# A change to a kernel

A Trainium2 kernel in raw Bass. Each change is traced through the code before it is run; then its result is given, and at the end why.

## The inputs

From the reference program:

~~~python
kernel_name = 'mk_gps_d1_gnn_r8_a1f707'
~~~

The reference program's inputs, by name, type and shape:

~~~text
x: float32 [1250, 512]
src: int32 [40000]
dst: int32 [40000]
edge_attr_20: float32 [40000, 20]
edge_attr_3: float32 [40000, 3]
edge_weight: float32 [40000]
L0_gnn_W_in2f_s: float32 [128, 128]
L0_gnn_W_in2f_v: float32 [128, 128]
L0_gnn_Wf1: float32 [20, 128]
L0_gnn_bf1: float32 [128]
L0_gnn_Wf2: float32 [128, 768]
L0_gnn_bf2: float32 [768]
L0_gnn_W1_s: float32 [256, 128]
L0_gnn_W1_v: float32 [256, 128]
L0_gnn_W2_s: float32 [128, 128]
L0_gnn_W2_v: float32 [128, 128]
L0_mix_Wq: float32 [512, 512]
L0_mix_bq: float32 [512]
L0_mix_Wk: float32 [512, 512]
L0_mix_bk: float32 [512]
L0_mix_Wv: float32 [512, 512]
L0_mix_bv: float32 [512]
L0_mix_Wo: float32 [512, 512]
L0_mix_bo: float32 [512]
L0_mix_gamma: float32 [512]
L0_mix_beta: float32 [512]
L0_ffn_router_w: float32 [8, 512]
L0_ffn_w_gate: float32 [8, 512, 1024]
L0_ffn_w_up: float32 [8, 512, 1024]
L0_ffn_w_down: float32 [8, 1024, 512]
~~~

## The kernel

This version passes the check below. Parts that the changes do not touch are left out, as marked.

~~~python
from contextlib import ExitStack
import concourse.bass as bass
from concourse import mybir
import numpy as np
F32 = mybir.dt.float32
BF16 = mybir.dt.bfloat16
I32 = mybir.dt.int32
U32 = mybir.dt.uint32
ALU = mybir.AluOpType
ACT = mybir.ActivationFunctionType
AX = mybir.AxisListType
P = 128
N, D = 1250, 512
# ... lines 14 to 27 stand in the diff
NB = NG * TS
assert N <= W * NB
# ... lines 30 to 35 left out
SMAX = (MAXIT + 1) * NS // TS
SCOLS = -(-SMAX // P)
ZB = 3
# ... lines 39 to 44 stand in the diff
GT = P // GR
ZG = -(-(NB + 1) * GT // P)
ZR = NB * GR // P
ZI = ZG + ZR
H = 8
EX, HID = 8, 1024
HM = HID // P
BLK = 128
NBLK = 2 * N // BLK + EX
# ... lines 54 to 56 left out
Y1 = float(np.sqrt(3.0 / (4.0 * np.pi)))
# ... lines 58 to 60 left out
C_ID, C_TRI, C_IOTA = 0, P, 2 * P
# ... lines 62 to 76 stand in the diff
    c[:, C_TRI:C_TRI + P] = np.triu(np.ones((P, P)), 1)
# ... lines 78 to 87 stand in the diff
    pick = c[:, C_PICK:C_REACH].reshape(P, ZI, NB)
    for d in range(ZI):
        b = d * (P // GT) + p // GT if d < ZG else (d - ZG) * (P // GR) + p // GR
        pick[p[b < NB], d, b[b < NB]] = 1.0
        c[:, C_REACH + d] = p % GT * GR if d < ZG else GR - 1 - p % GR
        spare = NT * GT + d * P + p if d < ZG else (NT + ZG * GR + d - ZG) * P + p
        own = p % GT if d < ZG else p % GR
        if d < ZG:
            spare = np.where(b == NB, own, spare)
        c[:, C_SPARE + d], c[:, C_OWN + d] = spare, own - spare
    for b in range(NB):
        c[b, C_SEL + b] = c[P // 2 + b, C_SEL + b] = 1.0
    c[:, C_COL + NB - 1] = c[:, C_COL + NB - 1 + P // 2] = 1.0
    return c
class Chain:
    def __init__(self, eng, sem):
        self.eng, self.sem, self.n = eng, sem, 0
    def __call__(self, ins):
        self.n += 1
        ins.then_inc(self.sem, 1)
        self.eng.wait_ge(self.sem, self.n)
def gps_layer(nc, t, out):
    ctx = ExitStack()
    with ctx:
        def sb(name, shape, dt=F32):
            return ctx.enter_context(nc.sbuf_tensor(name, shape, dt))
        def sem(name):
            return ctx.enter_context(nc.semaphore(name))
        table = nc.dram_tensor("node_table", (N, D), F32, kind="Internal").ap()
        edge_list = nc.dram_tensor("edge_list", ((NT + ZG * GR + ZR) * P, RECW), F32, kind="Internal").ap()
        z_rows = nc.dram_tensor("z_rows", (N, D), F32, kind="Internal").ap()
        slot_token = nc.dram_tensor("slot_token", ((NBLK + 1) * BLK, 1), I32, kind="Internal").ap()
# ... lines 120 to 126 stand in the diff
        mv = sb("mv", [P, NC_, 2])
        rstd = sb("rstd", [P, NC_])
        small = sb("small", [P, 4])
        st_group = sb("st_group", [1, SCOLS * P], I32)
        scratch = sb("scratch", [P, TS * SCOLS * P])
        st_tile = scratch[0:1, :].bitcast(I32).rearrange("p (j s) -> p j s", j=TS)
# ... lines 133 to 147 left out
        load_c = sem("load_c")
# ... lines 149 to 173 stand in the diff
            picked = sbi("picked", [P, ZI, NB])
            tail, tail_r, tail_ok = sbi("tail", [P, ZI]), sbi("tail_r", [P, ZI]), sbi("tail_ok", [P, ZI])
            tail_i, rest_i, zero_at = sbi("tail_i", [P, ZI], I32), sbi("rest_i", [P, ZI], I32), sbi("zero_at", [P, ZI], I32)
# ... lines 177 to 179 left out
            tile0, tile1 = sbi("tile0", [P, NG, TS]), sbi("tile1", [P, NG, TS])
            spread = sbi("spread", [P, TS, NG])
# ... lines 182 to 190 stand in the diff
            eq = sbi("eq", [P, 2, QC, W])
# ... lines 192 to 194 left out
            bf2, brow = ks[:3, 0, :], ks[:3, 1, :]
            xT = sbi("xT", [P, DJ, N])
            xn = sbi("xn", [P, NC_, D])
            wq, wk, wv, wo = (sbi(n, [P, DJ, D]) for n in ("wq", "wk", "wv", "wo"))
            rows = sbi("rows", [P, 5, D])
            bq = sbi("bq", [P, DJ])
            vs = sbi("vs", [P, 2, DJ, P + 2])
            den = sbi("den", [P, 2, H])
# ... lines 203 to 211 stand in the diff
            member_s, cast_s, col_mm, counted, tile_mm, based, diag_s, row_mm = (sem(n_) for n_ in (
# ... lines 213 to 226 stand in the diff
            load_m, zeros_out = sem("load_m"), sem("zero_rows_out")
            k_mm, v_mm, k_biased, v_rows, k_exp, ks_rows, kv_mm, kvb_s = (sem(n_) for n_ in (
# ... lines 229 to 232 left out
            nchain, mchain, achain = sem("norm_chain"), sem("mix_chain"), sem("mix_chain_a")
# ... lines 234 to 240 stand in the diff
            NORM_AT = {8: (0, 1), 9: (2, 3), 10: (4, 5), 11: (6, 7), 12: (8, 9)}
# ... lines 242 to 252 left out
            assert PROJ_END <= NQ
# ... lines 254 to 271 stand in the diff
                        sp.dma_start(bf2[k:k + 1, :], t["bf2"]).then_inc(load_e, 16)
                    sp.dma_start(w_in[:, 0, :], t["L0_gnn_W_in2f_s"]).then_inc(load_w, 16)
                    sp.dma_start(w_in[:, 1, :], t["L0_gnn_W_in2f_v"]).then_inc(load_w, 16)
# ... lines 275 to 277 left out
                    sp.dma_start(w2[:, 0, :], t["L0_gnn_W2_s"]).then_inc(load_w, 16)
                    sp.dma_start(w2[:, 1, :], t["L0_gnn_W2_v"]).then_inc(load_w, 16)
                    sp.dma_start(routw[:], t["routw"]).then_inc(load_w, 16)
                    sp.dma_start(wk[:], t["wk"]).then_inc(load_m, 16)
                    sp.dma_start(wv[:], t["wv"]).then_inc(load_m, 16)
                    for i, n in enumerate(("bk", "bv", "bo", "gamma", "beta")):
                        sp.dma_start(rows[:, i, :], t[n].to_broadcast([P, D])).then_inc(load_m, 16)
# ... lines 285 to 287 left out
                    sp.wait_ge(zeros_made, 1)
# ... lines 289 to 326 stand in the diff
                    pool.wait_ge(zeros_made, 1)
# ... lines 328 to 331 left out
                    for u in range(NQ):
                        if u == 0:
                            pool.wait_ge(placed_cols, 1)
# ... lines 335 to 341 stand in the diff
                                out=edge_list, out_offset=bass.IndirectOffsetOnAxis(ap=place[:n_, c:c + 1].bitcast(U32), axis=0),
# ... lines 343 to 364 stand in the diff
                        if c == 0:
                            pe.wait_ge(pos_read, 2 * NB)
                            pe.wait_ge(tabs_done, 1)
                        if c >= 2:
                            pe.wait_ge(turned_copied, c - 1)
                        for j in range(DJ):
                            src = xn[:CR, c, 0:P] if j == 0 else xn[:CR, c, P + j - 1:D:3]
                            ins = nc.tensor.transpose(bank[c % 2][:, j * CR:(j + 1) * CR], src, const[:CR, C_ID:C_ID + CR])
                        ins.then_inc(pe_s, 1)
                    def table_rows(c):
# ... lines 375 to 384 stand in the diff
                        if c == 0:
# ... lines 386 to 388 left out
                        for j in range(DJ):
                            ins = nc.tensor.matmul(bank[c % 2][:CR, :], xT[:, j, c * CR:(c + 1) * CR], wk[:, j, :],
# ... lines 391 to 402 stand in the diff
                        pe.wait_ge(v_rows, c + 1)
# ... lines 404 to 445 left out
                        ins.then_inc(p_mm, 1)
# ... lines 447 to 460 stand in the diff
                        position(b, b, 0, CC)
# ... lines 462 to 475 stand in the diff
                        if u - 1 in TURN_AT:
# ... lines 477 to 491 left out
                        if u - 1 in PROJ_AT:
# ... lines 493 to 508 stand in the diff
                            act.wait_ge(zeroed, 16 * ZI)
# ... lines 510 to 512 left out
                    def copy_table(c):
# ... lines 514 to 520 stand in the diff
                            act.wait_ge(table_out[c], 16 * (NC_ // 2))
                        else:
                            act.wait_ge(ks_rows, c - 1)
                        nc.scalar.activation(ke[:CR, c % 2, :], kt_[:CR, c % 2, :], ACT.Relu, scale=-1.0).then_inc(achain, 1)
                        act.wait_ge(achain, c + 1)
                        nc.scalar.activation(ke[:CR, c % 2, :], ke[:CR, c % 2, :], ACT.Exp, scale=-1.0).then_inc(k_exp, 1)
# ... lines 527 to 537 left out
                    def copy_o(c):
# ... lines 539 to 543 left out
                        nc.scalar.copy(aoT[:, c % 2, :, :], bank[2][:, 0:DJ * CR].rearrange("p (j n) -> p j n", j=DJ)).then_inc(o_turned, 1)
                    def root(c):
                        r = rstd[:CR, c:c + 1]
                        act.wait_ge(mvar, c + 1)
                        nc.scalar.activation(r, r, ACT.Ln).then_inc(mlog, 1)
                        act.wait_ge(mlog, c + 1)
# ... lines 550 to 569 stand in the diff
                            act.wait_ge(root_ln, 1)
                            nc.scalar.activation(rstd[:CR, :], rstd[:CR, :], ACT.Exp, scale=-0.5).then_inc(root_done, 1)
# ... lines 572 to 584 left out
                def _(dve):
# ... lines 586 to 610 stand in the diff
                                                       ALU.subtract, ALU.max).then_inc(x_read, 1)
                    def position(n_, b, c0, c1):
                        dve.wait_ge(pos_mm, n_ + 1)
# ... lines 614 to 620 stand in the diff
# ... lines 621 to 645 left out
                        nc.vector.tensor_tensor(tb[:, 0:TS, :].rearrange("p j s -> p s j"), t_lo[:], t_hi[:], ALU.mult).then_inc(tabs_s, 1)
                    def keys(c):
# ... lines 648 to 650 left out
                        nc.vector.tensor_tensor(kt_[:CR, c % 2, :], bank[c % 2][:CR, :], rows[:CR, 0, :], ALU.add).then_inc(k_biased, 1)
                    def values(c):
# ... lines 653 to 659 stand in the diff
# ... lines 660 to 706 left out
                    def mixed(c):
                        yy = y[:CR, c % 2, :]
                        dve.wait_ge(mroot, c + 1)
                        mlink(nc.vector.tensor_scalar(yy, yy, mv[:CR, c, 0:1], rstd[:CR, c:c + 1], ALU.subtract, ALU.mult))
# ... lines 711 to 736 stand in the diff
# ... lines 737 to 739 left out
# ... lines 740 to 771 stand in the diff
# ... lines 772 to 799 left out
# ... lines 800 to 807 stand in the diff
# ... lines 808 to 1229 left out
        with ExitStack() as inner:
            def sbi(name, shape, dt=F32):
                return inner.enter_context(nc.sbuf_tensor(name, shape, dt))
# ... lines 1233 to 1241 left out
            with nc.Block() as block:
# ... lines 1243 to 1246 left out
                def _(sp):
                    with sp.Fori(0, EX // 2 - 1) as e2:
                        for u in range(2):
                            end = sp.value_load(starts[0:1, bass.ds(e2 * 2 + (u + 1), 1)], min_val=1, max_val=NBLK)
# ... lines 1251 to 1264 left out
                def _(pe):
# ... lines 1266 to 1273 left out
                    with pe.Fori(0, EX // 2) as e2:
                        for u in range(2):
                            first = pe.value_load(starts[0:1, bass.ds(e2 * 2 + u, 1)], min_val=0, max_val=NBLK)
                            end = pe.value_load(starts[0:1, bass.ds(e2 * 2 + (u + 1), 1)], min_val=1, max_val=NBLK)
# ... lines 1278 to 1360 left out
def kernel(**inputs):
    import concourse.bacc as bacc
# ... lines 1363 to 1386 stand in the diff
        "wq": _by_component(a["L0_mix_Wq"]), "wk": _by_component(a["L0_mix_Wk"]), "wv": _by_component(a["L0_mix_Wv"]),
        "wo": np.ascontiguousarray(a["L0_mix_Wo"].reshape(DJ, P, D).transpose(1, 0, 2)),
        "bq": np.ascontiguousarray(a["L0_mix_bq"].reshape(DJ, P).T),
# ... lines 1390 to 1396 stand in the diff
# ... lines 1397 to 1405 left out
~~~

## The check

Each version is built for the chip and then run in the instruction-level simulator with its race detector on. The run must end, and the outputs must be finite and agree with the reference within bounds. A version can fail by a data race, a semaphore race, a deadlock, NaN or inf, wrong values, a read of memory that it has not written, or a refusal by the build. The simulator fills memory that was never written with NaN and refuses most reads of bytes that still belong to an earlier tile.

## Change 1, to the kernel above

~~~diff
--- before.py
+++ after.py
@@ -14,14 +14,17 @@
 NC_, CR = 10, 125
 DJ = D // P
 E = 40000
-EC = 313
+EP, EC = 125, 320
+assert EP * EC == E
 EF = E // P
 ELAST = E - EF * P
-assert EC == EF + 1 and 0 < ELAST < P
-EM = 320
+EK = EF + 1
+assert 0 < ELAST < P and EK <= EC
 QC = 4
-NQ = -(-EC // QC)
+NQ = -(-EK // QC)
 FG = 4
+GC = FG * QC
+NF = -(-NQ // FG)
 W = 32
 NG = -(-N // P)
 TS = P // W
@@ -39,6 +42,8 @@
 YB = 10
 SC = 16
 R = 20
+REC = 32
+RC, RONE, RY = 20, 21, 24
 RO, RDST, RECW = P, 2 * P, 2 * P + 4
 NT = E // P + 1 + NB + 1
 GR = 16
@@ -62,15 +67,15 @@
 C_REV = C_IOTA + NB
 C_ONE = C_REV + EX
 C_TILE = C_ONE + P
-NCONST = C_TILE + SCOLS
-C_TRI2 = 0
+NKEEP = C_TILE + SCOLS
+C_TRI2 = NKEEP
 C_PICK = C_TRI2 + P
 C_REACH = C_PICK + ZI * NB
 C_SPARE = C_REACH + ZI
 C_OWN = C_SPARE + ZI
 C_SEL = C_OWN + ZI
 C_COL = C_SEL + NB
-NSORT = C_COL + P + NB - 1
+NCONST = C_COL + P + NB - 1
 def constants():
     c = np.zeros((P, NCONST), np.float32)
     c[:, C_ID:C_ID + P] = np.eye(P)
@@ -78,10 +83,7 @@
     c[:, C_IOTA:C_IOTA + NB] = np.arange(NB)
     c[:, C_REV:C_REV + EX] = EX - np.arange(EX)
     c[:, C_ONE:C_ONE + P] = 1.0
-    c[:, C_TILE:] = np.arange(P)[:, None] + P * np.arange(SCOLS)
-    return c
-def sort_constants():
-    c = np.zeros((P, NSORT), np.float32)
+    c[:, C_TILE:NKEEP] = np.arange(P)[:, None] + P * np.arange(SCOLS)
     half = np.triu(np.ones((P // 2, P // 2)), 1)
     c[:P // 2, C_TRI2:C_TRI2 + P // 2] = c[P // 2:, C_TRI2 + P // 2:C_TRI2 + P] = half
     p = np.arange(P)
@@ -120,7 +122,7 @@
         y_rows = nc.dram_tensor("y_rows", (NBLK * BLK, D), F32, kind="Internal").ap()
         psum = ctx.enter_context(nc.psum_tensor("psum", [P, 8 * 512], F32))
         bank = [psum[:, i * 512:(i + 1) * 512] for i in range(8)]
-        const = sb("const", [P, NCONST])
+        const = sb("const", [P, NKEEP])
         ident = const[:, C_ID:C_ID + P]
         xrow = sb("xrow", [P, NC_, D])
         stats = sb("stats", [P, NC_, 6])
@@ -149,25 +151,24 @@
         load_x = sem("load_x")
         load_e = sem("load_e")
         load_s = sem("load_s")
-        load_r = sem("load_r")
         load_f = sem("load_f")
         load_w = sem("load_w")
         with ExitStack() as inner:
             def sbi(name, shape, dt=F32):
                 return inner.enter_context(nc.sbuf_tensor(name, shape, dt))
-            to_i = sbi("to_i", [P, EC], I32)
-            sconst = sbi("sconst", [P, NSORT])
-            at_i = sbi("at_i", [P, EC], I32)
-            at_f = sbi("at_f", [P, EC])
-            bk = sbi("bk", [P, EC], BF16)
-            from_i = sbi("from_i", [P, EC], I32)
-            member_ = sbi("member", [P, NB * EM], BF16)
-            member = member_[:].rearrange("p (b t) -> p b t", b=NB)[:, :, 0:EC]
+            to_i = sbi("to_i", [P, EK], I32)
+            sconst = sbi("sconst", [P, NCONST - NKEEP])
+            at_i = sbi("at_i", [P, EK], I32)
+            at_f = sbi("at_f", [P, EK])
+            bk = sbi("bk", [P, EK], BF16)
+            from_i = sbi("from_i", [P, EK], I32)
+            member_ = sbi("member", [P, NB * EC], BF16)
+            member = member_[:].rearrange("p (b t) -> p b t", b=NB)[:, :, 0:EK]
             cum = to_i[:].bitcast(F32)
             base_i = at_i
-            base = sbi("base", [P, EC], BF16)
-            place_f = sbi("place_f", [P, 2, EC])
-            place = sbi("place", [P, EC], I32)
+            base = sbi("base", [P, EK], BF16)
+            place_f = sbi("place_f", [P, 2, EK])
+            place = sbi("place", [P, EK], I32)
             tri_b, sel_b, col_b = sbi("tri_b", [P, P], BF16), sbi("sel_b", [P, NB], BF16), sbi("col_b", [P, P + NB - 1], BF16)
             cnt_i, nt, off, end = sbi("edges_i", [P, 1], I32), sbi("nt", [P, 1]), sbi("off", [P, 1]), sbi("end", [P, 1])
             diag = sbi("diag", [P // 2, 3, NB])
@@ -182,9 +183,9 @@
             tb = sbi("tb", [P, TS + 1, SCOLS])
             t_lo, t_hi = sbi("t_lo", [P, SCOLS, TS]), sbi("t_hi", [P, SCOLS, TS])
             half = sbi("half", [P, 1])
-            geo = sbi("geo", [P, 6, EC])
-            vec, wgt, rn, rsq = geo[:, 0:3, :], geo[:, 3, :], geo[:, 4, :], geo[:, 5, :]
-            cc = sbi("cc", [P, EC, TS])
+            raw = sbi("raw", [P, 2, GC, REC])
+            rsq, rn, rc = sbi("rsq", [P, GC, 3]), sbi("rn", [P, 2, GC]), sbi("rc", [P, GC])
+            cc = sbi("cc", [P, 2, GC, TS])
             wf1 = sbi("wf1", [P, QC * P])
             fT = sbi("fT", [P, 2, FG, P])
             soft = sbi("soft", [P, 2, QC * P])
@@ -203,9 +204,8 @@
             spare = member_[:].bitcast(F32)
             qT = spare[:, 0:DJ * N].rearrange("p (m n) -> p m n", m=DJ)
             ke = spare[:, DJ * N:DJ * N + 2 * D].rearrange("p (a d) -> p a d", a=2)
-            geo_ = geo[:].rearrange("p a t -> p (a t)")
-            kt_ = geo_[:, 0:2 * D].rearrange("p (a d) -> p a d", a=2)
-            kvb = geo_[:, 2 * D:2 * D + DJ * (P + 2)].rearrange("p (g d) -> p g d", g=DJ)
+            kt_ = sbi("kt_", [P, 2, D])
+            kvb = sbi("kvb", [P, DJ, P + 2])
             zeros = xT[:].rearrange("p m n -> p (m n)")[:, 0:GR * RECW]
             qe, tab, y, ao = ke, ke, ks, kt_
             aoT = vs[:].rearrange("p a g d -> p (a g d)")[:, 0:2 * DJ * CR].rearrange("p (a j n) -> p a j n", a=2, j=DJ)
@@ -213,14 +213,15 @@
                 "member_done", "constants_cast", "counts_mm", "tiles_counted", "tile_starts_mm", "bases_done", "diagonals", "rows_mm"))
             pos_mm, pos_read, placed_cols, zero_idx, zeros_made, zeroed = (sem(n_) for n_ in (
                 "positions_mm", "positions_read", "places_done", "zero_rows_found", "tail_zeros", "tail_zeros_out"))
-            chain_p, sq_done, len_ln, len_root, inv_len, cc_done, half_done = (sem(n_) for n_ in (
-                "unit_vectors", "squares_done", "length_log", "length_root", "inverse_length", "factors_done", "half_done"))
+            raw_in = [sem("edges_in0"), sem("edges_in1")]
+            cleared, wf1_clear, one_done, raw_turned, f_done, sq_done, len_ln, inv_len, cc_done= (sem(n_) for n_ in (
+                "inputs_cleared", "radial_weights_cleared", "ones_column", "edges_turned", "edges_copied",
+                "squares_done", "length_log", "inverse_length", "factors_done"))
             tabs_s, tabs_mm, tabs_done, bias_z = sem("tables_found"), sem("tables_mm"), sem("tables_done"), sem("bias_cleared")
-            q_in = [sem("radial_in0"), sem("radial_in1")]
             quad_mm, quad_exp, capped, quad_ln, x_read, hot_done = (sem(n_) for n_ in (
                 "radial_mm", "radial_exp", "radial_capped", "radial_ln", "records_made", "onehots_done"))
             placed = [sem(f"records_placed{i}") for i in range(3)]
-            chain = sem("sort_chain")
+            chain, gchain = sem("sort_chain"), sem("weights_chain")
             var_ready, root_ln, root_done, mean_s, pe_s = (sem(n_) for n_ in ("var_ready", "norm_log", "norm_root", "norm_done", "turned"))
             turned_copied, table_mm, table_copied, table_out = (
                 sem("turned_copied"), sem("table_mm"), sem("table_copied"), [sem("table_out0"), sem("table_out1")])
@@ -234,7 +235,9 @@
             QS = [(m, n0, nn) for m in range(DJ) for n0, nn in COLS]
             HP = bank[6:8]
             CC, MM = 64, 5
-            RING = 5
+            PB, TQ = (bank[0], bank[1], bank[2], bank[4]), bank[3]
+            TAB = (bank[0], bank[1], bank[2], bank[4], bank[5])
+            RING = len(PB)
             POS_AT = {u: range((u - 1) * 4, u * 4) for u in range(1, 11)}
             STAT_AT = {2: (0, 1), 3: (2, 3), 4: (4, 5), 5: (6, 7), 6: (8, 9)}
             ROOT_AT = 7
@@ -254,18 +257,29 @@
             with nc.Block() as block:
                 @block.sync
                 def _(sp):
-                    sp.dma_start(to_i[:], t["src"]).then_inc(load_s, 16)
-                    sp.dma_start(sconst[:], t["sort_consts"]).then_inc(load_c, 16)
-                    sp.dma_start(const[:], t["consts"]).then_inc(load_c, 16)
-                    sp.dma_start(vec[:], t["vector"]).then_inc(load_r, 16)
-                    sp.dma_start(wgt[:], t["weight"]).then_inc(load_r, 16)
-                    sp.dma_start(wf1[:], t["wf1"]).then_inc(load_f, 16)
-                    def radial(g):
-                        n_ = min(FG, NQ - g * FG)
-                        sp.dma_start(fT[:, g % 2, 0:n_, :], t["radial"][:, g * FG:g * FG + n_, :]).then_inc(q_in[g % 2], 16)
-                    radial(0)
-                    sp.dma_start(from_i[:], t["dst"]).then_inc(load_e, 16)
-                    radial(1)
+                    flat = lambda n: t[n].rearrange("p t -> (p t)")
+                    main = lambda n: flat(n)[0:P * EF].rearrange("(p t) -> p t", t=EF)
+                    last = lambda n: flat(n)[P * EF:E].rearrange("(p t) -> p t", t=1)
+                    rows_ = t["records"].rearrange("p t r -> (p t) r")
+                    sp.dma_start(to_i[:, 0:EF], main("src")).then_inc(load_s, 16)
+                    sp.wait_ge(cleared, 1)
+                    sp.dma_start(to_i[:ELAST, EF:EK], last("src")).then_inc(load_s, 16)
+                    sp.dma_start(sconst[:], t["consts"][:, NKEEP:]).then_inc(load_c, 16)
+                    sp.dma_start(const[:], t["consts"][:, 0:NKEEP]).then_inc(load_c, 16)
+                    def edges(g):
+                        c0, n_ = g * GC, min(GC, EF - g * GC)
+                        sp.dma_start(raw[:, g % 2, 0:n_, :], rows_[0:P * EF, :].rearrange("(p t) r -> p t r", t=EF)[:, c0:c0 + n_, :]).then_inc(raw_in[g % 2], 16)
+                        if c0 + n_ == EF:
+                            sp.dma_start(raw[:ELAST, g % 2, n_, :], rows_[P * EF:E, :]).then_inc(raw_in[g % 2], 16)
+                    sp.wait_ge(cleared, 2)
+                    edges(0)
+                    edges(1)
+                    sp.wait_ge(wf1_clear, 1)
+                    for j in range(QC):
+                        sp.dma_start(wf1[j * W:j * W + R, j * P:(j + 1) * P], t["L0_gnn_Wf1"]).then_inc(load_f, 16)
+                        sp.dma_start(wf1[j * W + RONE:j * W + RONE + 1, j * P:(j + 1) * P], t["bf1"].rearrange("p o -> o p")).then_inc(load_f, 16)
+                    sp.dma_start(from_i[:, 0:EF], main("dst")).then_inc(load_e, 16)
+                    sp.dma_start(from_i[:ELAST, EF:EK], last("dst")).then_inc(load_e, 16)
                     for c in range(NC_):
                         sp.dma_start(xrow[:CR, c, :], t["x"][c * CR:(c + 1) * CR, :]).then_inc(load_x, 16)
                     for k in range(3):
@@ -289,38 +303,25 @@
                     for b in range(MINBLK, NBLK):
                         sp.dma_start(y_rows[b * BLK:(b + 1) * BLK, :], zeros[:, 0:D]).then_inc(zeros_out, 16)
                     for u in range(NQ):
-                        if u % FG == 0 and FG < u + FG < NQ:
-                            g = u // FG + 1
-                            sp.wait_ge(quad_mm, (g - 1) * FG)
-                            radial(g)
+                        if u % FG == 3 and u // FG + 2 < NF:
+                            g = u // FG + 2
+                            sp.wait_ge(raw_turned, g - 1)
+                            sp.wait_ge(cc_done, g - 1)
+                            edges(g)
                         if u - 2 in TURN_AT:
                             c = TURN_AT[u - 2]
                             sp.wait_ge(table_copied, c + 1)
                             sp.dma_start(table[c * CR:(c + 1) * CR, :], tab[:CR, c % 2, :]).then_inc(table_out[c % 2], 16)
-                    sp.wait_ge(load_e, 16 * 4)
+                    sp.wait_ge(load_e, 16 * 5)
                     sp.wait_ge(load_w, 16 * 8)
                     sp.wait_ge(load_m, 16 * 10)
                     for i in range(2):
                         sp.wait_ge(table_out[i], 16 * (NC_ // 2))
                 @block.gpsimd
                 def _(pool):
-                    link = Chain(pool, chain_p)
-                    nc.gpsimd.memset(half[:], 0.5).then_inc(half_done, 1)
+                    nc.gpsimd.memset(half[:], 0.5)
+                    nc.gpsimd.memset(wf1[:], 0.0).then_inc(wf1_clear, 1)
                     nc.gpsimd.memset(zeros, 0.0).then_inc(zeros_made, 1)
-                    pool.wait_ge(load_r, 16 * 2)
-                    link(nc.gpsimd.tensor_tensor(rn[:], vec[:, 0, :], vec[:, 0, :], ALU.mult))
-                    for i in (1, 2):
-                        link(nc.gpsimd.tensor_tensor(rsq[:], vec[:, i, :], vec[:, i, :], ALU.mult))
-                        ins = nc.gpsimd.tensor_tensor(rn[:], rn[:], rsq[:], ALU.add)
-                        if i == 1:
-                            link(ins)
-                    ins.then_inc(sq_done, 1)
-                    nc.gpsimd.tensor_copy(cc[:, :, 0], wgt[:])
-                    pool.wait_ge(inv_len, 1)
-                    link(nc.gpsimd.tensor_tensor(rn[:], rn[:], wgt[:], ALU.mult))
-                    for i in range(3):
-                        ins = nc.gpsimd.tensor_tensor(cc[:, :, 1 + i], vec[:, i, :], rn[:], ALU.mult)
-                    ins.then_inc(cc_done, 1)
                     nc.gpsimd.memset(ones3[:], 1.0)
                     nc.gpsimd.memset(bias3[:], 0.0).then_inc(bias_z, 1)
                     pool.wait_ge(zero_idx, 1)
@@ -335,7 +336,7 @@
                         if u == CC // QC:
                             pool.wait_ge(placed_cols, 2)
                         pool.wait_ge(x_read, u + 1)
-                        for j in range(min(QC, EC - u * QC)):
+                        for j in range(min(QC, EK - u * QC)):
                             c = u * QC + j
                             n_ = P if c < EF else ELAST
                             nc.gpsimd.indirect_dma_start(
@@ -343,22 +344,31 @@
                                 in_=rec[:n_, u % 3, j, :], in_offset=None).then_inc(placed[u % 3], 16)
                     pool.wait_ge(zeroed, 16 * ZI)
                     for i in range(3):
-                        pool.wait_ge(placed[i], 16 * sum(min(QC, EC - u * QC) for u in range(i, NQ, 3)))
+                        pool.wait_ge(placed[i], 16 * sum(min(QC, EK - u * QC) for u in range(i, NQ, 3)))
                 @block.tensor
                 def _(pe):
                     def quad(u):
                         g = u // FG
-                        pe.wait_ge(q_in[g % 2], 16 * (g // 2 + 1))
+                        pe.wait_ge(f_done, g + 1)
+                        k_ = W * min(QC, EK - u * QC)
                         if u == 0:
-                            pe.wait_ge(load_f, 16)
+                            pe.wait_ge(load_f, 16 * 2 * QC)
                         if u >= 2:
                             pe.wait_ge(x_read, u - 1)
-                        nc.tensor.matmul(HP[u % 2][:], fT[:, g % 2, u % FG, :], wf1[:], start=True, stop=True).then_inc(quad_mm, 1)
+                        nc.tensor.matmul(HP[u % 2][:, 0:k_ * P // W], fT[:k_, g % 2, u % FG, :], wf1[:k_, 0:k_ * P // W], start=True, stop=True).then_inc(quad_mm, 1)
+                    def turn_edges(g):
+                        pe.wait_ge(one_done, g + 1)
+                        if g >= 1:
+                            pe.wait_ge(f_done, g)
+                        for i in range(min(FG, NQ - g * FG)):
+                            n_ = min(QC, EK - (g * FG + i) * QC)
+                            ins = nc.tensor.transpose(TQ[:W * n_, i * P:(i + 1) * P], raw[:, g % 2, i * QC:i * QC + n_, :].rearrange("p t r -> p (t r)"), ident)
+                        ins.then_inc(raw_turned, 1)
                     def position(n_, b, c0, c1):
                         if n_ >= RING:
                             pe.wait_ge(pos_read, n_ - RING + 1)
-                        nc.tensor.matmul(bank[n_ % RING][:, 0:c1 - c0], tri_b[:], member[:, b, c0:c1], start=True, stop=False)
-                        nc.tensor.matmul(bank[n_ % RING][:, 0:c1 - c0], sel_b[:, b:b + 1].to_broadcast([P, P]), base[:, c0:c1],
+                        nc.tensor.matmul(PB[n_ % RING][:, 0:c1 - c0], tri_b[:], member[:, b, c0:c1], start=True, stop=False)
+                        nc.tensor.matmul(PB[n_ % RING][:, 0:c1 - c0], sel_b[:, b:b + 1].to_broadcast([P, P]), base[:, c0:c1],
                                          start=False, stop=True).then_inc(pos_mm, 1)
                     def turn_x(c):
                         pe.wait_ge(mean_s, c + 1)
@@ -375,10 +385,10 @@
                         pe.wait_ge(turned_copied, c + 1)
                         if c == 0:
                             pe.wait_ge(load_w, 16 * 8)
-                        if c >= 2:
-                            pe.wait_ge(table_copied, c - 1)
+                        if c >= 1:
+                            pe.wait_ge(table_copied, c)
                         for j in range(DJ):
-                            ins = nc.tensor.matmul(bank[2 + c % 2][:CR, j * P:(j + 1) * P], xT[:, j, c * CR:(c + 1) * CR],
+                            ins = nc.tensor.matmul(bank[2][:CR, j * P:(j + 1) * P], xT[:, j, c * CR:(c + 1) * CR],
                                                    w_in[:, min(j, 1), :], start=True, stop=True)
                         ins.then_inc(table_mm, 1)
                     def keys(c):
@@ -391,12 +401,12 @@
                                                    start=(j == 0), stop=(j == DJ - 1))
                         ins.then_inc(k_mm, 1)
                     def values(c):
-                        if c < 2:
+                        if c == 0:
                             pe.wait_ge(table_copied, NC_)
                         else:
-                            pe.wait_ge(v_rows, c - 1)
+                            pe.wait_ge(v_rows, c)
                         for j in range(DJ):
-                            ins = nc.tensor.matmul(bank[2 + c % 2][:CR, :], xT[:, j, c * CR:(c + 1) * CR], wv[:, j, :],
+                            ins = nc.tensor.matmul(bank[2][:CR, :], xT[:, j, c * CR:(c + 1) * CR], wv[:, j, :],
                                                    start=(j == 0), stop=(j == DJ - 1))
                         ins.then_inc(v_mm, 1)
                     def kv_sums(c):
@@ -447,14 +457,15 @@
                     pe.wait_ge(cast_s, 1)
                     for b in range(NB):
                         pe.wait_ge(member_s, b + 1)
-                        ins = nc.tensor.matmul(bank[MM][:, 0:EC], col_b[:, NB - 1 - b:NB - 1 - b + P], member[:, b, :],
+                        ins = nc.tensor.matmul(bank[MM][:, 0:EK], col_b[:, NB - 1 - b:NB - 1 - b + P], member[:, b, :],
                                                start=(b == 0), stop=(b == NB - 1))
                     ins.then_inc(col_mm, 1)
                     pe.wait_ge(counted, 1)
-                    nc.tensor.matmul(bank[MM][:, 320:321], sconst[:, C_TRI2:C_TRI2 + P], nt[:], start=True, stop=True).then_inc(tile_mm, 1)
+                    nc.tensor.matmul(bank[MM][:, 320:321], sconst[:, C_TRI2 - NKEEP:C_TRI2 - NKEEP + P], nt[:], start=True, stop=True).then_inc(tile_mm, 1)
                     pe.wait_ge(diag_s, 1)
                     nc.tensor.matmul(bank[MM][:, 328:328 + 3 * NB], const[:P // 2, C_ONE:C_ONE + P], diag[:].rearrange("p a b -> p (a b)"),
                                      start=True, stop=True).then_inc(row_mm, 1)
+                    turn_edges(0)
                     quad(0)
                     pe.wait_ge(based, 1)
                     for b in range(NB):
@@ -462,14 +473,16 @@
                     for u in range(NQ):
                         if u:
                             quad(u)
+                        if u % FG == 2 and u // FG + 1 < NF:
+                            turn_edges(u // FG + 1)
                         for b in POS_AT.get(u, ()):
-                            position(NB + b, b, CC, EC)
+                            position(NB + b, b, CC, EK)
                         if u == TABS_AT:
                             pe.wait_ge(tabs_s, 1)
                             pe.wait_ge(pos_read, 2 * NB)
                             for k in range(TS + 1):
                                 for j in range(SCOLS):
-                                    ins = nc.tensor.matmul(bank[k][0:1, j * P:(j + 1) * P], tb[:, k, j:j + 1], ident, start=True, stop=True)
+                                    ins = nc.tensor.matmul(TAB[k][0:1, j * P:(j + 1) * P], tb[:, k, j:j + 1], ident, start=True, stop=True)
                             ins.then_inc(tabs_mm, 1)
                         if u in TURN_AT:
                             turn_x(TURN_AT[u])
@@ -493,16 +506,31 @@
                             project(PROJ_AT[u - 1])
                 @block.scalar
                 def _(act):
+                    def lengths(g):
+                        act.wait_ge(sq_done, g + 1)
+                        nc.scalar.activation(rn[:, g % 2, :], rn[:, g % 2, :], ACT.Ln).then_inc(len_ln, 1)
+                        act.wait_ge(len_ln, g + 1)
+                        nc.scalar.activation(rn[:, g % 2, :], rn[:, g % 2, :], ACT.Exp, scale=-0.5).then_inc(inv_len, 1)
+                    def copy_edges(g):
+                        act.wait_ge(raw_turned, g + 1)
+                        if g >= 2:
+                            act.wait_ge(quad_mm, (g - 1) * FG)
+                        n_ = min(FG, NQ - g * FG)
+                        if g == NF - 1:
+                            nc.scalar.copy(fT[:W, g % 2, n_ - 1, :], TQ[:W, (n_ - 1) * P:n_ * P])
+                            n_ -= 1
+                        nc.scalar.copy(fT[:, g % 2, 0:n_, :], TQ[:, 0:n_ * P].rearrange("p (i e) -> p i e", e=P)).then_inc(f_done, 1)
                     def exponent(u):
+                        n_ = P * min(QC, EK - u * QC)
                         act.wait_ge(quad_mm, u + 1)
                         if u >= 2:
                             act.wait_ge(x_read, u - 1)
-                        nc.scalar.activation(soft[:, u % 2, :], HP[u % 2][:], ACT.Exp).then_inc(quad_exp, 1)
+                        nc.scalar.activation(soft[:, u % 2, 0:n_], HP[u % 2][:, 0:n_], ACT.Exp).then_inc(quad_exp, 1)
                     def logarithm(u):
                         act.wait_ge(capped, u + 1)
                         if u == 0:
-                            act.wait_ge(half_done, 1)
-                        nc.scalar.activation(soft[:, u % 2, :], soft[:, u % 2, :], ACT.Ln, scale=0.5, bias=half[:, 0:1]).then_inc(quad_ln, 1)
+                            act.wait_ge(wf1_clear, 1)
+                        nc.scalar.activation(soft[:, u % 2, 0:P * min(QC, EK - u * QC)], soft[:, u % 2, 0:P * min(QC, EK - u * QC)], ACT.Ln, scale=0.5, bias=half[:, 0:1]).then_inc(quad_ln, 1)
                     def copy_x(c):
                         act.wait_ge(pe_s, c + 1)
                         if c == 0:
@@ -514,7 +542,7 @@
                         act.wait_ge(table_mm, c + 1)
                         if c >= 2:
                             act.wait_ge(table_out[c % 2], 16 * (c // 2))
-                        nc.scalar.mul(tab[:CR, c % 2, :], bank[2 + c % 2][:CR, :], float(P) ** -0.5).then_inc(table_copied, 1)
+                        nc.scalar.mul(tab[:CR, c % 2, :], bank[2][:CR, :], float(P) ** -0.5).then_inc(table_copied, 1)
                     def key_exp(c):
                         act.wait_ge(k_biased, c + 1)
                         if c < 2:
@@ -550,20 +578,20 @@
                         nc.scalar.activation(r, r, ACT.Exp, scale=-0.5).then_inc(mroot, 1)
                     nc.scalar.preload_act_table_set("natural_log_exp_and_others")
                     act.wait_ge(load_c, 16 * 2)
-                    nc.scalar.copy(col_b[:], sconst[:, C_COL:C_COL + P + NB - 1])
+                    nc.scalar.copy(col_b[:], sconst[:, C_COL - NKEEP:C_COL - NKEEP + P + NB - 1])
                     nc.scalar.copy(tri_b[:], const[:, C_TRI:C_TRI + P])
-                    nc.scalar.copy(sel_b[:], sconst[:, C_SEL:C_SEL + NB]).then_inc(cast_s, 1)
-                    act.wait_ge(sq_done, 1)
-                    nc.scalar.activation(rn[:], rn[:], ACT.Ln).then_inc(len_ln, 1)
-                    act.wait_ge(len_ln, 1)
-                    nc.scalar.activation(rn[:], rn[:], ACT.Exp, scale=-0.5).then_inc(len_root, 1)
-                    act.wait_ge(len_root, 1)
-                    nc.scalar.mul(rn[:], rn[:], Y1).then_inc(inv_len, 1)
+                    nc.scalar.copy(sel_b[:], sconst[:, C_SEL - NKEEP:C_SEL - NKEEP + NB]).then_inc(cast_s, 1)
+                    lengths(0)
+                    copy_edges(0)
                     for u in range(NQ + 1):
                         if u < NQ:
                             exponent(u)
                         if u >= 1:
                             logarithm(u - 1)
+                        if u % FG == 1 and u // FG + 1 < NF:
+                            lengths(u // FG + 1)
+                        if u % FG == 2 and u // FG + 1 < NF:
+                            copy_edges(u // FG + 1)
                         if u == ROOT_AT:
                             act.wait_ge(var_ready, 1)
                             nc.scalar.activation(rstd[:CR, :], rstd[:CR, :], ACT.Ln).then_inc(root_ln, 1)
@@ -586,25 +614,47 @@
                     link = Chain(dve, chain)
                     nlink = Chain(dve, nchain)
                     mlink = Chain(dve, mchain)
+                    glink = Chain(dve, gchain)
+                    def weights_a(g):
+                        n_ = min(GC, EK - g * GC)
+                        dve.wait_ge(raw_in[g % 2], 16 * (g // 2 + 1) + (16 if g == NF - 1 else 0))
+                        r = raw[:, g % 2]
+                        nc.vector.memset(r[:, 0:n_, RONE], 1.0).then_inc(one_done, 1)
+                        if g >= 2:
+                            dve.wait_ge(cc_done, g - 1)
+                        glink(nc.vector.tensor_tensor(rsq[:, 0:n_], r[:, 0:n_, RY:RY + 3], r[:, 0:n_, RY:RY + 3], ALU.mult))
+                        nc.vector.tensor_reduce(rn[:, g % 2, 0:n_], rsq[:, 0:n_], AX.X, ALU.add).then_inc(sq_done, 1)
+                    def weights_b(g):
+                        n_ = min(GC, EK - g * GC)
+                        r = raw[:, g % 2, 0:n_]
+                        if g >= 2:
+                            dve.wait_ge(hot_done, (g - 1) * FG)
+                        nc.vector.tensor_copy(cc[:, g % 2, 0:n_, 0], r[:, :, RC])
+                        dve.wait_ge(inv_len, g + 1)
+                        glink(nc.vector.scalar_tensor_tensor(rc[:, 0:n_], rn[:, g % 2, 0:n_], Y1, r[:, :, RC], ALU.mult, ALU.mult))
+                        nc.vector.tensor_tensor(cc[:, g % 2, 0:n_, 1:4], r[:, :, RY:RY + 3], rc[:, 0:n_].unsqueeze(2).to_broadcast([P, n_, 3]),
+                                                ALU.mult).then_inc(cc_done, 1)
                     def cap(u):
                         iota = const[:, C_IOTA:C_IOTA + W].unsqueeze(1)
-                        n_ = min(QC, EC - u * QC)
+                        n_ = min(QC, EK - u * QC)
                         if u >= 2:
                             dve.wait_ge(hot_done, u - 1)
                         nc.vector.tensor_tensor(eq[:, u % 2, 0:n_], iota.to_broadcast([P, n_, W]),
                                                 at_f[:, u * QC:u * QC + n_].unsqueeze(2).to_broadcast([P, n_, W]), ALU.is_equal)
                         dve.wait_ge(quad_exp, u + 1)
-                        nc.vector.tensor_scalar(soft[:, u % 2, :], soft[:, u % 2, :], 1e13, None, ALU.min).then_inc(capped, 1)
+                        nc.vector.tensor_scalar(soft[:, u % 2, 0:n_ * P], soft[:, u % 2, 0:n_ * P], 1e13, None, ALU.min).then_inc(capped, 1)
                     def record(u):
-                        n_ = min(QC, EC - u * QC)
+                        n_ = min(QC, EK - u * QC)
                         if u >= 3:
                             dve.wait_ge(placed[u % 3], 16 * QC * (u // 3))
                         r = rec[:, u % 3, 0:n_]
                         nc.vector.tensor_copy(r[:, :, RDST].bitcast(I32), from_i[:, u * QC:u * QC + n_])
                         dve.wait_ge(capped, u + 1)
+                        if u % FG == 0:
+                            dve.wait_ge(cc_done, u // FG + 1)
                         nc.vector.tensor_tensor(r[:, :, RO:RDST].rearrange("p j (v w) -> p j v w", v=4),
                                                 eq[:, u % 2, 0:n_].unsqueeze(2).to_broadcast([P, n_, 4, W]),
-                                                cc[:, u * QC:u * QC + n_, :].unsqueeze(3).to_broadcast([P, n_, 4, W]), ALU.mult).then_inc(hot_done, 1)
+                                                cc[:, u // FG % 2, u % FG * QC:u % FG * QC + n_, :].unsqueeze(3).to_broadcast([P, n_, 4, W]), ALU.mult).then_inc(hot_done, 1)
                         dve.wait_ge(quad_ln, u + 1)
                         nc.vector.scalar_tensor_tensor(r[:, :, 0:P], HP[u % 2][:, 0:n_ * P].rearrange("p (j f) -> p j f", j=n_), LOG2,
                                                        soft[:, u % 2, 0:n_ * P].rearrange("p (j f) -> p j f", j=n_),
@@ -614,7 +664,7 @@
                         if n_ >= 2:
                             dve.wait_ge(pos_read, n_ - 1)
                         nc.vector.copy_predicated(place_f[:, n_ % 2, c0:c1], member[:, b, c0:c1].bitcast(mybir.dt.uint16),
-                                                  bank[n_ % RING][:, 0:c1 - c0]).then_inc(pos_read, 1)
+                                                  PB[n_ % RING][:, 0:c1 - c0]).then_inc(pos_read, 1)
                     def tables():
                         dve.wait_ge(row_mm, 1)
                         link(nc.vector.tensor_copy(nrow[:].rearrange("p a b -> p (a b)"), bank[MM][:, 328:328 + 3 * NB]))
@@ -653,7 +703,7 @@
                         dve.wait_ge(v_mm, c + 1)
                         if c >= 2:
                             dve.wait_ge(kv_mm, c - 1)
-                        nc.vector.tensor_tensor(vs[:CR, c % 2, :, 0:P], bank[2 + c % 2][:CR, :].rearrange("p (g d) -> p g d", g=DJ),
+                        nc.vector.tensor_tensor(vs[:CR, c % 2, :, 0:P], bank[2][:CR, :].rearrange("p (g d) -> p g d", g=DJ),
                                                 rows[:CR, 1, :].rearrange("p (g d) -> p g d", g=DJ), ALU.add).then_inc(v_rows, 1)
                         dve.wait_ge(k_exp, c + 1)
                         nc.vector.scalar_tensor_tensor(ks[:CR, c % 2, :], kt_[:CR, c % 2, :], 0.0, ke[:CR, c % 2, :],
@@ -711,26 +761,30 @@
                         mlink(nc.vector.tensor_tensor(yy, yy, rows[:CR, 3, :], ALU.mult))
                         mlink(nc.vector.tensor_tensor(yy, yy, rows[:CR, 4, :], ALU.add))
                         mlink(nc.vector.tensor_tensor(xrow[:CR, c, :], xrow[:CR, c, :], yy, ALU.add))
+                    nc.vector.memset(to_i[:, EF:EK], 0).then_inc(cleared, 1)
+                    nc.vector.memset(from_i[:, EF:EK], 0)
+                    nc.vector.memset(raw[:], 1.0).then_inc(cleared, 1)
                     nc.vector.memset(rec[:, :, :, RDST:], 0.0)
                     link(nc.vector.memset(place_f[:], 0.0))
-                    dve.wait_ge(load_s, 16)
+                    dve.wait_ge(load_s, 16 * 2)
                     link(nc.vector.tensor_scalar(at_i[:], to_i[:], float(DIV_M), None, ALU.mult))
                     link(nc.vector.tensor_scalar(at_i[:], at_i[:], DIV_S, None, ALU.arith_shift_right))
                     link(nc.vector.scalar_tensor_tensor(bk[:], at_i[:], float(-NB), to_i[:], ALU.mult, ALU.add))
-                    link(nc.vector.memset(bk[ELAST:, EF:EC], -1.0))
+                    link(nc.vector.memset(bk[ELAST:, EF:EK], -1.0))
                     for b in range(NB):
                         nc.vector.tensor_scalar(member[:, b, :], bk[:], float(b), None, ALU.is_equal).then_inc(member_s, 1)
                     nc.vector.tensor_copy(at_f[:], at_i[:])
+                    weights_a(0)
                     dve.wait_ge(load_c, 16 * 2)
                     dve.wait_ge(col_mm, 1)
-                    col = bank[MM][:, 0:EC]
+                    col = bank[MM][:, 0:EK]
                     link(nc.vector.tensor_tensor_scan(cum, col, place_f[:, 0, :], 0.0, ALU.add, ALU.max))
-                    link(nc.vector.tensor_scalar(cnt_i[:], cum[:, EC - 1:EC], float(P - 1), None, ALU.add))
+                    link(nc.vector.tensor_scalar(cnt_i[:], cum[:, EK - 1:EK], float(P - 1), None, ALU.add))
                     link(nc.vector.tensor_scalar(cnt_i[:], cnt_i[:], P.bit_length() - 1, None, ALU.arith_shift_right))
                     nc.vector.tensor_copy(nt[:], cnt_i[:]).then_inc(counted, 1)
                     dve.wait_ge(tile_mm, 1)
                     link(nc.vector.tensor_scalar(off[:], bank[MM][:, 320:321], float(P), float(P), ALU.mult, ALU.add))
-                    nc.vector.tensor_tensor(end[:], off[:], cum[:, EC - 1:EC], ALU.add)
+                    nc.vector.tensor_tensor(end[:], off[:], cum[:, EK - 1:EK], ALU.add)
                     link(nc.vector.scalar_tensor_tensor(base_i[:], cum[:], off[:, 0:1], col, ALU.add, ALU.subtract))
                     for k, v in enumerate((nt, off, end)):
                         ins = nc.vector.tensor_scalar(diag[:, k, :], const[:P // 2, C_ID:C_ID + NB], v[:P // 2, 0:1], None, ALU.mult)
@@ -740,32 +794,36 @@
                     nc.vector.tensor_copy(base[:], base_i[:]).then_inc(based, 1)
                     dve.wait_ge(row_mm, 1)
                     er_ = bank[MM][:, 328 + 2 * NB:328 + 3 * NB].unsqueeze(1).to_broadcast([P, ZI, NB])
-                    link(nc.vector.tensor_tensor(picked[:], sconst[:, C_PICK:C_PICK + ZI * NB].rearrange("p (d b) -> p d b", b=NB), er_, ALU.mult))
+                    link(nc.vector.tensor_tensor(picked[:], sconst[:, C_PICK - NKEEP:C_PICK - NKEEP + ZI * NB].rearrange("p (d b) -> p d b", b=NB), er_, ALU.mult))
                     link(nc.vector.tensor_reduce(tail[:], picked[:], AX.X, ALU.add))
                     link(nc.vector.tensor_copy(tail_i[:], tail[:]))
                     nc.vector.tensor_scalar(rest_i[:, 0:ZG], tail_i[:, 0:ZG], P - 1, None, ALU.bitwise_and)
                     link(nc.vector.tensor_scalar(rest_i[:, ZG:], tail_i[:, ZG:], GR - 1, None, ALU.bitwise_and))
                     link(nc.vector.tensor_copy(tail_r[:], rest_i[:]))
-                    link(nc.vector.tensor_tensor(tail_ok[:], sconst[:, C_REACH:C_REACH + ZI], tail_r[:], ALU.is_ge))
+                    link(nc.vector.tensor_tensor(tail_ok[:], sconst[:, C_REACH - NKEEP:C_REACH - NKEEP + ZI], tail_r[:], ALU.is_ge))
                     link(nc.vector.scalar_tensor_tensor(tail_ok[:], tail_r[:], 0.0, tail_ok[:], ALU.is_gt, ALU.mult))
                     link(nc.vector.tensor_tensor(tail[:, 0:ZG], tail[:, 0:ZG], tail_r[:, 0:ZG], ALU.subtract))
                     link(nc.vector.tensor_scalar(tail[:, 0:ZG], tail[:, 0:ZG], 1.0 / GR, None, ALU.mult))
-                    link(nc.vector.tensor_tensor(tail[:], tail[:], sconst[:, C_OWN:C_OWN + ZI], ALU.add))
+                    link(nc.vector.tensor_tensor(tail[:], tail[:], sconst[:, C_OWN - NKEEP:C_OWN - NKEEP + ZI], ALU.add))
                     link(nc.vector.tensor_tensor(tail[:], tail[:], tail_ok[:], ALU.mult))
-                    nc.vector.tensor_tensor(zero_at[:], tail[:], sconst[:, C_SPARE:C_SPARE + ZI], ALU.add).then_inc(zero_idx, 1)
+                    nc.vector.tensor_tensor(zero_at[:], tail[:], sconst[:, C_SPARE - NKEEP:C_SPARE - NKEEP + ZI], ALU.add).then_inc(zero_idx, 1)
+                    weights_b(0)
                     for b in range(NB):
                         position(b, b, 0, CC)
                     dve.wait_ge(pos_read, NB)
                     nc.vector.tensor_tensor(place[:, 0:CC], place_f[:, 0, 0:CC], place_f[:, 1, 0:CC], ALU.add).then_inc(placed_cols, 1)
-                    dve.wait_ge(cc_done, 1)
-                    dve.wait_ge(load_e, 16 * 4)
+                    dve.wait_ge(load_e, 16 * 5)
                     for u in range(NQ + 1):
                         if u < NQ:
                             cap(u)
                         if u >= 1:
                             record(u - 1)
+                        if u % FG == 0 and u // FG + 1 < NF:
+                            weights_a(u // FG + 1)
+                        if u % FG == 2 and u // FG + 1 < NF:
+                            weights_b(u // FG + 1)
                         for b in POS_AT.get(u, ()):
-                            position(NB + b, b, CC, EC)
+                            position(NB + b, b, CC, EK)
                         if u - 1 in POS_AT and u not in POS_AT:
                             dve.wait_ge(pos_read, 2 * NB)
                             nc.vector.tensor_tensor(place[:, CC:], place_f[:, 0, CC:], place_f[:, 1, CC:], ALU.add).then_inc(placed_cols, 1)
@@ -800,8 +858,8 @@
                         if u == TABS_AT:
                             dve.wait_ge(tabs_mm, 1)
                             for j in range(TS):
-                                nc.vector.tensor_copy(st_tile[:, j, :], bank[j][0:1, 0:SCOLS * P])
-                            nc.vector.tensor_scalar(st_group[:], bank[TS][0:1, 0:SCOLS * P], float(NG - 1), None, ALU.min).then_inc(tabs_done, 1)
+                                nc.vector.tensor_copy(st_tile[:, j, :], TAB[j][0:1, 0:SCOLS * P])
+                            nc.vector.tensor_scalar(st_group[:], TAB[TS][0:1, 0:SCOLS * P], float(NG - 1), None, ALU.min).then_inc(tabs_done, 1)
                         if u in K_AT:
                             keys(K_AT[u])
                         if u in V_AT:
@@ -1363,24 +1421,14 @@
     from concourse.bass_utils import run_bass_kernel_spmd
     a = {k: np.asarray(v) for k, v in inputs.items()}
     f32 = a["edge_weight"].dtype
-    def columns(v, fill):
-        w = np.full((P, EC) + v.shape[1:], fill, v.dtype)
-        w[:, :EF] = v[:P * EF].reshape((P, EF) + v.shape[1:])
-        w[:ELAST, EF] = v[P * EF:]
-        return w
-    radial = np.zeros((P, NQ * QC, W), f32)
-    radial[:, :EC, :R] = columns(a["edge_attr_20"], 0)
-    radial[:, :EC, R] = 1.0
-    wf1 = np.zeros((QC, W, QC, P), f32)
-    for j in range(QC):
-        wf1[j, :R, j], wf1[j, R, j] = a["L0_gnn_Wf1"], a["L0_gnn_bf1"]
+    records = np.concatenate([a["edge_attr_20"], a["edge_weight"][:, None], np.zeros((E, 3), f32), a["edge_attr_3"],
+                              np.zeros((E, REC - RY - 3), f32)], axis=1)
     four = lambda w: np.ascontiguousarray(np.stack([w[:, 0, :, 0], w[:, 1, :, 0], w[:, 1, :, 1], w[:, 0, :, 1]], axis=1).reshape(w.shape[0], D))
     host = {
-        "consts": constants(), "sort_consts": sort_constants(), "x": a["x"], "radial": radial.reshape(P, NQ, QC * W).transpose(2, 1, 0),
-        "src": columns(a["src"], 0), "dst": columns(a["dst"], 0), "weight": columns(a["edge_weight"], 0),
-        "vector": columns(a["edge_attr_3"], 1).transpose(0, 2, 1), "wf1": wf1.reshape(P, QC * P),
+        "consts": constants(), "x": a["x"], "records": records.reshape(EP, EC, REC),
+        "src": a["src"].reshape(EP, EC), "dst": a["dst"].reshape(EP, EC),
         "token_cols": np.ascontiguousarray(np.arange(N, dtype=np.int32).reshape(NC_, CR).T),
-        "bf2": four(a["L0_gnn_bf2"][:4 * P].reshape(1, 2, P, 2)),
+        "bf1": a["L0_gnn_bf1"].reshape(P, 1), "bf2": four(a["L0_gnn_bf2"][:4 * P].reshape(1, 2, P, 2)),
         "wf2": four(a["L0_gnn_Wf2"][:, :4 * P].reshape(P, 2, P, 2)),
         "w1s": np.ascontiguousarray(a["L0_gnn_W1_s"].reshape(P, 2, P)), "w1v": np.ascontiguousarray(a["L0_gnn_W1_v"].reshape(P, 2, P)),
         "routw": np.ascontiguousarray(a["L0_ffn_router_w"].T.reshape(DJ, P, EX).transpose(1, 0, 2)),
@@ -1390,7 +1438,7 @@
     }
     for n in ("bk", "bv", "bo", "gamma", "beta"):
         host[n] = a["L0_mix_" + n].reshape(1, D)
-    for n in ("L0_gnn_W_in2f_s", "L0_gnn_W_in2f_v", "L0_gnn_W2_s", "L0_gnn_W2_v",
+    for n in ("L0_gnn_W_in2f_s", "L0_gnn_W_in2f_v", "L0_gnn_Wf1", "L0_gnn_W2_s", "L0_gnn_W2_v",
               "L0_ffn_w_gate", "L0_ffn_w_up", "L0_ffn_w_down"):
         host[n] = a[n]
     nc = bacc.Bacc("TRN2", target_bir_lowering=False, num_devices=1)
~~~

### Trace

1. Hunks in order.
- Constants: EP=125, EC=320, EF=312, ELAST=64, EK=313, NQ=79, GC=16, NF=20. REC=32, RC=20, RONE=21, RY=24.
- `consts` and `sort_consts` become one array, split at NKEEP.
- SBUF: `geo` goes. `raw`, `rsq`, `rn`, `rc` and a small `cc` come, and `kt_` and `kvb` get their own space.
- Semaphores: `load_r`, `chain_p`, `q_in`, `len_root`, `half_done` go. `raw_in`, `cleared`, `wf1_clear`, `one_done`, `raw_turned`, `f_done`, `gchain` come.
- PSUM: positions ring over banks 0,1,2,4; `TQ` is bank 3; tables use 0,1,2,4,5; `table_rows` and `values` use bank 2 only.
- Sync loads flat edge data and group records. Pool loses the geometry; Vector gains `weights_a/b`.
- PE gains `turn_edges`. Scalar gains `lengths` and `copy_edges`.
- The host no longer packs `radial` and `wf1`.

2. Constants. The second half keeps its internal order, starting at NKEEP, and every `sconst` read subtracts NKEEP. `c[:, C_TILE:NKEEP]` does not run into the sort part. Splitting the last axis of `c[:, C_PICK:C_REACH]` stays a numpy view, so the writes to `pick` land in `c`. Closed.

3. Space. Removed: geo 7512 and old cc 5008 bytes. Added: raw 4096, rsq 192, rn 128, rc 64, cc 512, kt_ 4096, kvb 2080, in all 11168. The total falls by 1352 bytes. `member_` stays 40*320 bf16.

4. Host layout. Record columns are 20 + 1 + 3 + 3 + 5 = 32, so the weight is column 20 and the vector 24..26. `wf1` is cleared, rows j*32..+19 get Wf1 and row j*32+21 gets the bias. Weight and vector columns therefore meet zero rows, and column 21 is set to 1 by `memset(r[:, 0:n_, RONE], 1.0)`. `main` views 39936 values as (128,312) and `last` the remaining 64, the same edge mapping as the removed `columns`. Values agree.

5. Is column 312 ordered against its clears? `to_i[:, EF:EK]` is cleared with `cleared` 1 and Sync waits for 1 before the tail DMA. Vector then waits `load_s` 32, which implies the clear. `from_i` is cleared before the `raw` memset; Sync waits for 2 before the from_i tail, and Vector waits `load_e` 80 = two from_i plus three bf2 DMAs. Both close on those waits. The other printed `load_e` waiter is Sync's `sp.wait_ge(load_e, 16 * 5)`; any more would be in omitted lines.

6. `raw` slots. Groups 0 and 1 load after `cleared` 2. At u=3, g=2: Sync waits `raw_turned` 1 and `cc_done` 1, so the transposes and the Vector reads of group 0 are over. At u=71, g=19: it waits 18 and 18, so group 17 is over. u=75 gives g=20 and nothing. The wait in `weights_a(19)` is 16*10+16=176, and slot 1 receives ten main DMAs plus one tail. An increment of the next group cannot fill an earlier wait, because it is issued only after that group was consumed. This also keeps to the Trainium skill's DMA page, by which only the full count shows that the data landed.

7. Does group 19 read anything unwritten? It has 8 full columns and one column on 64 partitions; partitions 64+ of column 8 hold group 17's finite data. `lengths(19)` takes all 16 columns of `rn[:,1]`; columns 9..15 hold group 17's positive inverse lengths, so Ln is finite. Those edges are not scattered, since Pool uses `n_ = ELAST`. No NaN source here.

8. The same-engine chains on Vector. `rsq` is linked before the reduce. `rc` is linked before the cc product. `cc` column 0 is covered by `cc_done`, awaited in `record` when u%4==0. Rewriting `cc[g%2]` waits `hot_done` (g-1)*4, the last record of group g-2. Rewriting `rn` waits `cc_done` g-1. `rc` of g=1 is rewritten at u=2, after `record(0)` at u=1 waited `cc_done` 1. Sound.

9. `TQ` and `fT`. `turn_edges(g)` waits `one_done` g+1 and `f_done` g. `copy_edges(g)` waits `raw_turned` g+1 and, from g=2, `quad_mm` (g-1)*4, so slot g%2 is free. Last group: transposes have n_=4,4,1, so the third output is 32 partitions. Scalar copies that `[:W]` part separately, then two full ones, then increments once. Quad 78 reads 32 rows of `fT` and `wf1` and writes 128 columns; exponent, cap and logarithm use 128 as well. `ident` is loaded: PE passed `cast_s`, which follows `load_c` 32.

10. Deadlock at the start? Sync needs only Vector's clears, then Pool's wf1 clear and `zeros_made`. Vector does `weights_a(0)` before `col_mm`, needing only raw_in. Scalar does `lengths(0)`, then `copy_edges(0)`. PE reaches `turn_edges(0)` after `row_mm`, which Vector enables before `weights_b(0)`; that waits for inv_len 1, already independent of PE. No cycle.

11. In the loop, for group 1: Vector `weights_a(1)` at u=0, Scalar `lengths(1)` at u=1, Vector `weights_b(1)` and PE `turn_edges(1)` at u=2, Scalar copy at u=2, `quad(4)` later. Middle, g=10: the Sync load stands at u=35 and `weights_a` at u=36, while Sync's needs were met near u=30. Group 19: 71, 72, 73, 74, 74, and quad 76 follows. Table stores on Sync depend on earlier iterations.

12. The shorter ring. PE at u=2 issues positions 44..47, with the largest wait `pos_read` 44; Vector reaches 44 at the end of u=1 from positions 40..43. PE gets there without needing a later Vector step. No cycle.

13. Banks. Tables write bank 5 after `tabs_s`, which follows Vector's reading of MM; TAB is used alike in write and read. `table_rows(c)` waits `table_copied` c and `values(c)` waits `v_rows` c, so single bank 2 is serialized; the first values wait for table_copied 10. The bodies of `project` and `kv_sums` are omitted, so their banks cannot be checked.

14. Removed waits. `half_done` gives way to `wf1_clear`, set by the next Pool instruction; every Q7 core finishes its share of `half` before its share of `wf1`, and the increment needs all cores. `cc_done` moved into `record`. `kt_` and `kvb` no longer alias geometry, so no reader needs guarding; their first writers are partly omitted, but `keys` writes `kt_` before `key_exp` reads it.

15. Weighing. No printed line yields a fault. The riskiest new access is the reload of `raw[:, g % 2]` while two engines read it, closed by `sp.wait_ge(raw_turned, g - 1)` with `sp.wait_ge(cc_done, g - 1)`. Next is bank 3, closed by `pe.wait_ge(f_done, g)` for the printed users. A pass is expected, with the unseen bank users as the remaining doubt.

Verdict before the run: it passes the check (chance of passing: 78 in 100).

### Result

The version passed the check. It also gave the right result on a Trainium2 chip.

## Why change 1 passed

A near version failed with a data race:

~~~text
RaceCondition: Single-core race (core 0)
WRITE(from_i) without proper synchronization with prior op WRITE(from_i) which is DVE instruction #3, but this WRITE is only synchronized with DVE instructions through #2. The current op is SDMA packets on HWDGE queue of SP (qSPDynamicHW) engines 0,1,2,3,4,5,6,7,8,9,10,11,12,13,14,15 (#15 on engine 0).
Prior Instruction I-3227 : DVE Memset out=[dt.int32@from_i_set+312:[[313, 128], [1, 1]]] mode=Const constant=0 
[cut]
~~~

From that version to this one:

~~~diff
--- before.py
+++ after.py
@@ -763,6 +763,6 @@
                         mlink(nc.vector.tensor_tensor(xrow[:CR, c, :], xrow[:CR, c, :], yy, ALU.add))
                     nc.vector.memset(to_i[:, EF:EK], 0).then_inc(cleared, 1)
+                    nc.vector.memset(from_i[:, EF:EK], 0)
                     nc.vector.memset(raw[:], 1.0).then_inc(cleared, 1)
-                    nc.vector.memset(from_i[:, EF:EK], 0)
                     nc.vector.memset(rec[:, :, :, RDST:], 0.0)
                     link(nc.vector.memset(place_f[:], 0.0))
~~~

The near version breaks at column 312 of `from_i`, which two writers touch: the Vector clear over all 128 partitions, and Sync's 64-edge tail, `sp.dma_start(from_i[:ELAST, EF:EK], last("dst"))`. The clear carries no increment. It is covered only because it stands before `nc.vector.memset(raw[:], 1.0).then_inc(cleared, 1)` on the same engine, and Sync passes `sp.wait_ge(cleared, 2)` first.

Sync's count of 2 is reached by the `raw` memset, which is Vector instruction #3 here (to_i, from_i, raw), so all three are covered.

In the near version the `raw` memset is #2 and the `from_i` clear is #3. Its message says just that: the DMA write is "only synchronized with DVE instructions through #2", while the prior write is "DVE instruction #3", the Memset at `from_i_set+312`. A late clear could set `dst` of those 64 edges to 0; that effect was not run on a chip.

The deciding rule comes from the message: a wait on a compute instruction's increment covers that engine's compute instructions up to the one that increments, none after it. The Trainium skill calls the Vector queue strict FIFO, but states no completion order for an op without its own increment. This version's chip run gave the right result.

The trace in hindsight. Step 5 decided it, with "Sync waits for 2 before the from_i tail". It also gave the order, "`from_i` is cleared before the `raw` memset"; it left unsaid that the `from_i` clear has no increment of its own, so that this order alone covers it.

Recounted: 12520 bytes removed against 11168 added; 16*10+16=176 in `weights_a(19)`; 5*16=80 on `load_e`; `pos_read` 44 at position 47.

Step 13 left the banks of `project` and `kv_sums` open because those lines are not printed, and steps 5 and 14 leave omitted `load_e` waiters and `kt_`/`kvb` writers open. The pass shows that the checker found no fault there; it does not show which lines protect them.

To carry over. When a host-side fill becomes an on-chip clear followed by a partial DMA, check that each clear without its own increment stands, on its engine, before the compute instruction or drain whose increment the DMA queue waits for.
